# A change to a kernel

A Trainium2 kernel in raw Bass. Each change is traced through the code before it is run; then its result is given, and at the end why.

## The inputs

From the reference program:

~~~python
kernel_name = 'mk_xattn_seq_d1_seqx_r2_027cd3'
~~~

The reference program's inputs, by name, type and shape:

~~~text
x: float32 [8, 224, 512]
ctx_1024: float32 [8, 750, 512]
mask_BxS_bf0: bool [8, 224]
L0_xattn_sa_wqkv: float32 [512, 1536]
L0_xattn_sa_wproj: float32 [512, 512]
L0_xattn_sa_bproj: float32 [512]
L0_xattn_ed_wkv: float32 [512, 1024]
L0_xattn_ed_wq: float32 [512, 512]
L0_xattn_ed_wproj: float32 [512, 512]
L0_xattn_ed_bproj: float32 [512]
L0_xattn_ff_w1: float32 [512, 2048]
L0_xattn_ff_b1: float32 [2048]
L0_xattn_ff_w2: float32 [2048, 512]
L0_xattn_ff_b2: float32 [512]
L0_xattn_ln1_g: float32 [512]
L0_xattn_ln1_b: float32 [512]
L0_xattn_ln2_g: float32 [512]
L0_xattn_ln2_b: float32 [512]
L0_xattn_ln3_g: float32 [512]
L0_xattn_ln3_b: float32 [512]
~~~

## The kernel

This version passes the check below. Parts that the changes do not touch are left out, as marked.

~~~python
from contextlib import ExitStack
import concourse.bass as bass
from concourse import mybir
ALU = mybir.AluOpType
ACT = mybir.ActivationFunctionType
AX_X = mybir.AxisListType.X
F32 = mybir.dt.float32
F32R = mybir.dt.float32r
U8 = mybir.dt.uint8
P = 128
LN_EPS = 1e-5
CTX_TILES = 6
MASKED = -1e30
HI, LO = 0, 1
PASSES = ((HI, HI), (HI, LO), (LO, HI))
class WeightSplitter:
    def __init__(self, units, stage, landed, hi_done, lo_done):
        self.units, self.stage, self.landed = units, stage, landed
        self.hi_done, self.lo_done = hi_done, lo_done
    def load(self, sp, first=0, last=None):
        depth = len(self.stage)
        for n, (src, _, _) in list(enumerate(self.units))[first:last]:
            if n >= depth:
                sp.wait_ge(self.lo_done, n - depth + 1)
            sp.dma_start(self.stage[n % depth], src).then_inc(self.landed[n % depth], 16)
    def round_hi(self, act, n):
        depth = len(self.stage)
        _, dst, view = self.units[n]
        act.wait_ge(self.landed[n % depth], 16 * (n // depth + 1))
        act.copy(dst[:, HI], view(self.stage[n % depth])).then_inc(self.hi_done, 1)
    def keep_lo(self, eng, n):
        _, dst, view = self.units[n]
        eng.wait_ge(self.hi_done, n + 1)
        eng.tensor_tensor(dst[:, LO], view(self.stage[n % len(self.stage)]), dst[:, HI].bitcast(F32),
                          ALU.subtract).then_inc(self.lo_done, 1)
# ... lines 36 to 46 left out
class LayerNorm:
    def __init__(self, name, sem, sb, part, tiles, neg_half, offset):
        self.part, self.tiles, self.neg_half = part, tiles, neg_half
# ... lines 50 to 53 left out
        self.stats_done = sem(f"{name}_stats_done")
        self.aggr_done = sem(f"{name}_aggr_done")
        self.eps_done = sem(f"{name}_eps_done")
        self.rstd_done = sem(f"{name}_rstd_done")
        self.xhat_done = sem(f"{name}_xhat_done")
    def statistics(self, dve, t, src):
# ... lines 60 to 103 left out
    def wait_psum(self, eng, key):
        bank, n = self.place[key]
        eng.wait_ge(self.psum[bank], n + 1)
# ... lines 107 to 120 left out
def feed_forward(nc, top, cn, at, ps, weights, ctx_tokens, x, ff_w1, ff_b1, ff_w2, ff_b2, ed_bproj, ln_params, next_weights,
                 x_cols, cols, ffn_out):
    B, T, C = x.shape
    FF = ff_w1.shape[1]
    KT, HT, CH = C // P, FF // P, FF // C
# ... lines 126 to 135 left out
    def sem(name):
        return top.enter_context(nc.semaphore("ff_" + name))
# ... lines 138 to 154 left out
    x_landed, bias_landed = sem("x_landed"), sem("bias_landed")
    ln = LayerNorm("ln", sem, sb, P, 2, cn["neg_half"], 164352)
    xT_psum, xf_ready = sem("xT_psum"), sem("xf_ready")
    xhi_done, xlo_done = sem("xhi_done"), sem("xlo_done")
    h_psum, y_psum = sem("h_psum"), sem("y_psum")
    relu_done, hhi_done, hlo_done, y_done = (sem(n) for n in ("relu_done", "hhi_done", "hlo_done", "y_done"))
    y_stored = [sem(f"y_stored{i}") for i in range(2)]
    bias_ready, vec_landed, vec_psum, columns_ready = (
        sem(n) for n in ("bias_ready", "vec_landed", "vec_psum", "columns_ready"))
    cols_written, cols_stored = sem("cols_written"), sem("cols_stored")
# ... lines 165 to 173 left out
    ws = WeightSplitter(units, stage, [sem(f"w_landed{i}") for i in range(3)], sem("w_hi"), sem("w_lo"))
# ... lines 175 to 194 left out
    def sync(sp):
# ... lines 196 to 219 left out
        sp.wait_ge(ws.lo_done, len(units) - 2)
        sp.dma_start(cols["tile"], x_cols[0]).then_inc(cols["landed"], 16)
# ... lines 222 to 224 left out
    def gpsimd(pool):
# ... lines 226 to 230 left out
        pool.memset(cn["neg_half"][:], -0.5).then_inc(ready, 1)
        pool.memset(cn["one"][:], 1.0).then_inc(ready, 1)
        pool.wait_ge(ready, 4)
        ln.inverse_root(pool, 0)
        pool.wait_ge(ws.lo_done, 1)
        ws.keep_lo(pool, 1)
        for g in range(len(groups)):
            following = groups[g + 1] if g < LAST else ()
            for m in range(HT):
                i = HT * g + m
                pool.wait_ge(hhi_done, i + 1)
                pool.tensor_tensor(hT[:, LO, m % RING, 0:width(g)], hrelu[i % 2][:, 0:width(g)],
                                   hT[:, HI, m % RING, 0:width(g)].bitcast(F32), ALU.subtract).then_inc(hlo_done, 1)
# ... lines 244 to 247 left out
    def scalar(act):
        def prepare(h):
            for k in range(KT):
# ... lines 251 to 253 left out
                act.activation(xT_f32[:, k, place(h)], ps_x[:, k], ACT.Identity, bias=cn["columns"][:, 5 * KT + k:5 * KT + k + 1],
                               scale=cn["columns"][:, 4 * KT + k:4 * KT + k + 1]).then_inc(xf_ready, 1)
# ... lines 256 to 258 left out
        act.copy(cn["columns"][:], ps_h[0][:, 0:6 * KT + HT]).then_inc(columns_ready, 1)
# ... lines 260 to 280 left out
    def vector(dve):
        def normalise(h):
            dve.wait_ge(x_landed, 16 * h + 16)
            for t in range(2):
                ln.statistics(dve, t, xin[:, t])
# ... lines 286 to 295 left out
        def split(h, tiles_of):
            for k in tiles_of:
                dve.wait_ge(xf_ready, KT * h + k + 1)
                dve.tensor_copy(xT[:, HI, k, place(h)], xT_f32[:, k, place(h)]).then_inc(xhi_done, 1)
                dve.wait_ge(xhi_done, KT * h + k + 1)
                dve.tensor_tensor(xT[:, LO, k, place(h)], xT_f32[:, k, place(h)], xT[:, HI, k, place(h)].bitcast(F32),
                                  ALU.subtract).then_inc(xlo_done, 1)
        normalise(0)
        ws.keep_lo(dve, 0)
        split(0, range(KT))
        dve.wait_ge(ws.lo_done, 2)
        ws.keep_lo(dve, 2)
# ... lines 308 to 311 left out
        for g in range(len(groups)):
            following = groups[g + 1] if g < LAST else ()
            for m in range(HT):
                i = HT * g + m
                dve.wait_ge(relu_done, i + 1)
                dve.tensor_copy(hT[:, HI, m % RING, 0:width(g)], hrelu[i % 2][:, 0:width(g)]).then_inc(hhi_done, 1)
                for u in rounded_behind(g, m):
                    ws.keep_lo(dve, u)
# ... lines 320 to 334 left out
    def result(pe, g, c, of):
        pe.wait_ge(hlo_done, HT * g + KT * c + KT)
        if g == 0:
            pe.wait_ge(ws.lo_done, split_units[2, c])
# ... lines 339 to 347 left out
    def tensor(pe):
        def transposes(h):
# ... lines 350 to 352 left out
            for k in range(KT):
                for t in range(2):
                    if k == 0:
                        pe.wait_ge(ln.xhat_done, 2 * h + t + 1)
                    mm = pe.transpose(ps_x[:, k, P * t:P * (t + 1)], xhat[:, t, P * k:P * (k + 1)], cn["ident"][:])
                mm.then_inc(xT_psum, 1)
        def hidden(g, c):
            if c == 0 and g > 0:
                pe.wait_ge(xlo_done, KT * (groups[g][-1] + 1))
            if g == 0:
                pe.wait_ge(ws.lo_done, split_units[1, c])
# ... lines 364 to 374 left out
        pe.wait_ge(cn["ident_ready"], 4)
        transposes(0)
        pe.wait_ge(vec_landed, 16 * 7)
        pe.transpose(ps_h[0][:, 0:6 * KT + HT], vec_rows[:], cn["ident"][0:6 * KT + HT, 0:6 * KT + HT])\
# ... lines 379 to 400 left out
    return Stage(sync, gpsimd, scalar, vector, tensor, last={"tensor": last_result, "vector": last_add, "sync": last_store}, done={
        "weights": (ws.lo_done, len(units)), "hidden": (hlo_done, HT * len(groups)), "results": (y_done, TILES),
        "stored_0": (y_stored[0], 8 * TILES), "stored_1": (y_stored[1], 8 * TILES)})
def xattn_kernel(nc, x, ctx_in, mask, wqkv, wproj, bproj, ed_wkv, ed_wq, ed_wproj, ed_bproj,
                 ff_w1, ff_b1, ff_w2, ff_b2, ln1_g, ln1_b, ln2_g, ln2_b, ln3_g, ln3_b, out):
    B, T, C = x.shape
    FF = ff_w1.shape[1]
    KT = C // P
    ffn_out = nc.dram_tensor("ffn_out", (B * T, C), F32, kind="Internal").ap()
    res_out = nc.dram_tensor("res_out", (B, T, C), F32, kind="Internal").ap()
    q2_out = nc.dram_tensor("q2_out", (B, 2, KT, P, T), F32, kind="Internal").ap()
    col_rows = nc.dram_tensor("x_cols", (KT, P, B * T), F32, kind="Internal").ap()
    x_cols = col_rows.rearrange("k p (b t) -> b p k t", t=T)
    with ExitStack() as top:
        cn = {
            "ident": top.enter_context(nc.sbuf_tensor("ident", [P, P], F32)),
            "columns": top.enter_context(nc.sbuf_tensor("columns", [P, 6 * KT + FF // P], F32)),
            "one": top.enter_context(nc.sbuf_tensor("one", [P, 1], F32)),
# ... lines 419 to 425 stand in the diff
                "dram": col_rows, "landed": top.enter_context(nc.semaphore("cols_landed"))}
        base = nc.sbuf_base
        def at(name, shape, dt, offset):
            return nc.alloc_sbuf_tensor_at(name, shape, dt, offset=base + offset)
        w_c = at("w_c", [P, 2, KT, C], F32R, 22528)
        w_d = at("w_d", [P, 2, KT, C], F32R, 88064)
        ctx_ln = LayerNorm("ctx_ln", lambda n: top.enter_context(nc.semaphore(n)), at,
                           ctx_in.shape[1] // CTX_TILES, CTX_TILES, cn["neg_half"], 87616)
        sa_weights = {"q": w_a, "k": w_b, "v": w_c, "p": w_d}
        sources = {"q": wqkv[:, 0:C], "k": wqkv[:, C:2 * C], "v": wqkv[:, 2 * C:3 * C], "p": wproj}
        next_weights = [u for n in "qkvp" for u in weight_halves(sources[n], sa_weights[n], 32 if n in "qk" else None)]
        pair = top.enter_context(nc.psum_tensor("ps_pair", [P, 2, 512], F32))
        ps = [pair[:, 0], pair[:, 1], *(top.enter_context(nc.psum_tensor(f"ps_{i}", [P, 512], F32))[:] for i in range(2, 8))]
        ff = feed_forward(nc, top, cn, at, {"pair": pair[:], "all": ps}, [w_a, w_b, w_c, w_d], ctx_tokens, x, ff_w1, ff_b1, ff_w2,
# ... lines 440 to 446 stand in the diff
        with nc.Block() as block:
            @block.sync
            def _(sp):
                ff.sync(sp)
                for stage, *item in plan:
                    if stage != "ff":
                        (sa if stage == "sa" else ca).sync(sp, tuple(item))
# ... lines 454 to 457 left out
            def _(pool):
                ff.gpsimd(pool)
                for stage, *item in plan:
                    if stage != "ff":
                        (sa if stage == "sa" else ca).gpsimd(pool, tuple(item))
            @block.scalar
            def _(act):
                ff.scalar(act)
                for stage, *item in plan:
                    if stage != "ff":
                        (sa if stage == "sa" else ca).scalar(act, tuple(item))
            @block.vector
            def _(dve):
                ff.vector(dve)
                for stage, *item in plan:
                    if stage != "ff":
                        (sa if stage == "sa" else ca).vector(dve, tuple(item))
                    else:
                        ff.last["vector"](dve)
            @block.tensor
            def _(pe):
                ff.tensor(pe)
                for stage, *item in plan:
                    if stage != "ff":
# ... lines 482 to 490 stand in the diff
def turned_rest(m, a):
    return ("T_rest", 0, m, a)
def keys_of(G, a):
    return [("K", G, a, part) for part in range(2)]
def values_of(t):
    return [("V", 0, t, part) for part in range(2)]
def scores_of(first, last):
# ... lines 498 to 525 stand in the diff
    start = other.index(FIRST_IN_TURN)
    early = [item for slot in EARLY.values() for item in slot]
    assert set(early) >= set(other[:start])
    items = []
    for item in plan_self_attention(B):
        if item[0] == "other_stage":
            items += [("ca",) + o for o in EARLY.get(item[1:], ())]
        else:
            items.append(("sa",) + item)
    behind = items.index(("sa", "T_split", 0, 1)) + 1
    items[behind:behind] = [("ff", "last")]
    return items + [("ca",) + o for o in other[start:]]
class Stage:
# ... lines 539 to 542 left out
    def wait(self, eng, *names):
        for name in names:
            what, n = self.done[name]
            if name in ("outputs", "queries", "values"):
                what.wait_psum(eng, n)
            else:
                eng.wait_ge(what, n)
LAG = 2
ROUNDED = "TRQKY"
# ... lines 552 to 559 stand in the diff
    def after(name, b, m):
        read = [] if name == "P" else [(name + "_read", b, m)]
        rest = {"P": [("P_add", b, m)], "V": [], "R": [("R_split", b, m)]}.get(name, [("split", name, b, m)])
        if (name, m) == ("P", 1):
            rest += [("variance", b), ("finish", b)]
        if (name, m) == ("Y", 3):
# ... lines 566 to 574 stand in the diff
        items += [("T", 0, m), ("T_split", 0, m)]
    items.append(("load_columns", 1))
    for name, m in (("Q", 0), ("K", 0), ("Q", 1), ("K", 1), ("V", 0), ("V", 1)):
        read, rest = after(name, 0, m)
        items += [(name, 0, m)] + read + rest
        if (name, m) == ("K", 1):
            items.append(("masks", 0))
    for n in range(slots):
# ... lines 583 to 596 left out
            reads[n + 1].append(("sums_read", G))
            rests[n + 1].append(("scale", G))
            reads[n + 2].append(("scale_hi", G))
            rests[n + 2].append(("scale_lo", G))
        if b >= B - 1:
            items.append(("other_stage", n - 16 * B, BEFORE))
# ... lines 603 to 609 stand in the diff
            read, rest = after(name, c, m)
            reads[n + 1] += read
            rests[n + 1] += rest
        if b + 1 < B:
            if i in (3, 4):
                items.append(("T", b + 1, i - 3))
                rests[n + 1].append(("T_split", b + 1, i - 3))
            if i == 6 and b + 2 < B:
# ... lines 618 to 624 stand in the diff
        if n in Y_WEIGHTS:
# ... lines 626 to 649 stand in the diff
    H, HD, GH = 16, 32, 4
    TQ = T // 2
    SCALE = float(C) ** -0.5
    STACK = {"Q": (HI, LO, HI), "K": (HI, HI, LO)}
    KS = 3 * HD
    STACKED = 16 * 3
    TILES = 3
    def sem(name):
        return top.enter_context(nc.semaphore("sa_" + name))
    def sb(name, shape, dt, offset):
        return at("sa_" + name, shape, dt, offset)
    res = sb("res", [TQ, 2, C], F32, 153600)
    wy = sb("w_y", [P, 2, KT, C], F32R, 104448)
    fin = sb("fin", [TQ, 2, C], F32, 132096)
    bias = sb("bias", [TQ, C], F32, 136192)
    rhat = sb("rhat", [TQ, 2, C], F32, 128000)
    xT = sb("xT", [P, 2, KT, T], F32R, 6144)
    rT = sb("rT", [P, 2, KT, T], F32R, 120832)
    f32 = sb("f32", [P, TILES, C], F32, 0)
    rows = sb("rows", [P, 2, 2, 2, T], F32R, 13312)
    stack = {n: sb(f"{n}_stack", [KS, H, T], F32R, offset) for n, offset in (("Q", 38912), ("K", 53248))}
    v = sb("v", [TQ, 2, C], F32, 138240)
# ... lines 672 to 684 left out
    tin = cols["tile"]
    ctx = ctx_tokens[0:ctx_in.shape[1] // CTX_TILES]
    ps_s, ps_t, ps_o, ps_acc = ps[0:2], ps[2:4], ps[4:6], ps[6:8]
    ln2 = LayerNorm("ln2", sem, sb, TQ, 2, cn["neg_half"], 87424)
    mask_landed, res_landed, fin_landed, bias_landed = (
        sem(n) for n in ("mask_landed", "res_landed", "fin_landed", "bias_landed"))
    stacked = {n: [sem(f"{n}_stacked{m}") for m in range(KT)] for n in "QK"}
    causal_ready, mask_ready, mask_half, masks_ready, bias_added = (
        sem(n) for n in ("causal_ready", "mask_ready", "mask_half", "masks_ready", "bias_added"))
    s_psum, max_done, inv_done, recip_done = (sem(n) for n in ("s_psum", "max_done", "inv_done", "recip_done"))
    exp_done, t_psum, o_psum, rinvT_done, probT_done = (
        sem(n) for n in ("exp_done", "t_psum", "o_psum", "rinvT_done", "probT_done"))
    of_done, ohi_done, olo_done = sem("of_done"), sem("ohi_done"), sem("olo_done")
    t_read, hi_done, thi_done = sem("t_read"), sem("hi_done"), sem("thi_done")
# ... lines 699 to 708 stand in the diff
        if item[0] in ROUNDED:
            tile[item] = len(tile) % TILES, len(tile) // TILES
        if item[0] == "split":
            hi_count[item[1:]] = len(hi_count) + 1
        if item[0] in ("T_split", "R_split"):
            thi_count[(item[0][0],) + item[1:]] = len(thi_count) + 1
    last_of_x = {b: [i for i in plan if i[0] in ("Q", "K", "V") and i[1] == b][-1] for b in range(B)}
    def bank(item):
        return banks.bank(("sa",) + item)
    def wait_psum(eng, item):
        banks.wait_psum(eng, ("sa",) + item)
    def wait_read(eng, item):
        banks.wait_read(eng, ("sa",) + item)
# ... lines 722 to 731 left out
    def rounded(item, half):
        name, b, m = item
        if name in ("T", "R"):
            return (xT if name == "T" else rT)[:, half, 2 * m:2 * m + 2, :]
        return yT[:, half, m, :] if name == "Y" else rows[:, "QK".index(name), half, m % 2, :]
# ... lines 737 to 739 left out
    def load_mask(sp, b):
        sp.dma_start(mask_u8[:], mask[b].partition_broadcast(TQ)).then_inc(mask_landed, 16)
# ... lines 742 to 744 left out
        sp.dma_start(fin[:], tokens(ffn_tokens, b)).then_inc(fin_landed, 16)
    def sync(sp, item):
        name = item[0]
        if name == "start":
            ff.wait(sp, "hidden")
            load_mask(sp, 0)
# ... lines 751 to 758 stand in the diff
            sp.dma_start(tin, x_cols[b]).then_inc(cols["landed"], 16)
        if name == "split" and item[1] in "QK":
            _, n, b, m = item
            wait_tile_read(sp, item[1:])
            if b > 0:
                sp.wait_ge(s_psum, 16 * (b - 1) + GH * m + GH)
            for c, half in enumerate(STACK[n]):
                sp.dma_start(stack[n][HD * c:HD * (c + 1), GH * m:GH * (m + 1), :].bitcast(F32),
                             rounded(item[1:], half).bitcast(F32)).then_inc(stacked[n][m], 16)
# ... lines 768 to 770 left out
        if name == "load_residual":
            if item[1] == 0:
                ff.wait(sp, "stored_0", "stored_1")
                sp.dma_start(bias[:], bproj.partition_broadcast(TQ)).then_inc(bias_landed, 16)
# ... lines 775 to 783 left out
            if item[1] > 0:
                sp.wait_ge(res_stored, 16 * item[1])
            load_ffn(sp, item[1])
        if name == "store_queries":
            b = item[1]
            wait_tile_read(sp, ("Y", b, KT - 1))
# ... lines 790 to 803 stand in the diff
    def gpsimd(pool, item):
        name = item[0]
        if name == "start":
            ff.wait(pool, "hidden")
            pool.memset(causal[:], 0.0).then_inc(causal_ready, 1)
            pool.wait_ge(causal_ready, 1)
            pool.affine_select(out=causal[:], in_=causal[:], compare_op=ALU.is_ge, fill=MASKED, base=0,
                               pattern=[[TQ, 2], [-1, T]], channel_multiplier=1).then_inc(causal_ready, 1)
            pool.wait_ge(causal_ready, 2)
        if name == "split":
# ... lines 814 to 816 left out
            if n in "QK" and G >= 2:
                pool.wait_ge(stacked[n][(G - 2) % KT], STACKED * ((G - 2) // KT + 1))
            if n == "Y" and m == 0 and b > 0:
                pool.wait_ge(y_stored, 32 * b)
            split_exactly(pool, cn["one"], rounded(item[1:], HI), rounded(item[1:], LO), f_tile(item[1:]),
# ... lines 822 to 832 left out
                pool.wait_ge(bias_landed, 16)
            pool.wait_ge(res_landed, 16 * (b + 1))
            for t in range(2):
                pool.tensor_tensor(res[:, t], res[:, t], bias[:], ALU.add).then_inc(bias_added, 1)
        if name == "variance":
# ... lines 838 to 844 stand in the diff
        if name == "finish":
            b = item[1]
            pool.wait_ge(fin_landed, 16 * (b + 1))
            for t in range(2):
                wait_read(pool, ("P", b, t))
            pool.tensor_tensor(fin[:], res[:], fin[:], ALU.add).then_inc(fin_done, 1)
    def scalar(act, item):
# ... lines 852 to 865 left out
        if name == "scale_hi":
            G = item[1]
            act.wait_ge(of_done, G + 1)
            if G % KT == 0 and G > 0:
                wait_psum(act, ("P", G // KT - 1, 1))
            act.copy(oT[:, HI, G % KT], of[:, G % 2]).then_inc(ohi_done, 1)
# ... lines 872 to 879 stand in the diff
            act.wait_ge(cols["landed"], 16 * (b + 1))
            wait_tile_free(act, item)
            for k in range(2):
                ins = act.activation(f_tile(item)[:, k], tin[:, 2 * m + k], ACT.Identity,
                                     bias=cn["columns"][:, KT + 2 * m + k:KT + 2 * m + k + 1],
                                     scale=cn["columns"][:, 2 * m + k:2 * m + k + 1])
# ... lines 886 to 888 left out
        name, item = name[0], (name[0],) + item[1:]
        a = ps_acc[bank(item)]
        wait_psum(act, item)
        if name == "V":
# ... lines 893 to 898 left out
        if name == "R":
            m = item[2]
            for k in range(2):
                gain = 2 * KT + 2 * m + k
                ins = act.activation(f_tile(item)[:, k], a[:, T * k:T * (k + 1)], ACT.Identity,
                                     bias=cn["columns"][:, gain + KT:gain + KT + 1],
                                     scale=cn["columns"][:, gain:gain + 1])
        elif name in ("Q", "Y"):
            ins = act.mul(f_tile(item), a[:, 0:T], SCALE)
        elif name == "K":
            ins = act.copy(f_tile(item), a[:, 0:T])
        ins.then_inc(banks.read[bank(item)], 1)
    def vector(dve, item):
# ... lines 912 to 947 left out
        if name == "scale_lo":
            G = item[1]
            dve.wait_ge(ohi_done, G + 1)
            dve.tensor_tensor(oT[:, LO, G % KT], of[:, G % 2], oT[:, HI, G % KT].bitcast(F32),
                              ALU.subtract).then_inc(olo_done, 1)
        if name in ("T_split", "R_split"):
# ... lines 954 to 958 left out
            else:
                wait_read(dve, what)
                if what[1] > 0 and what[2] == 0:
                    wait_psum(dve, ("Y", what[1] - 1, KT - 1))
            dve.tensor_copy(rounded(what, HI), f_tile(what)).then_inc(thi_done, 1)
            dve.wait_ge(thi_done, thi_count[what])
            dve.tensor_tensor(rounded(what, LO), f_tile(what), rounded(what, HI).bitcast(F32),
                              ALU.subtract).then_inc(tile_read[tile[what][0]], 1)
        if name == "keep_y":
            ws.keep_lo(dve, item[1])
        if name == "P_add":
# ... lines 970 to 974 left out
            dve.tensor_tensor(res[:, t], ps_acc[bank(what)][0:TQ, :], res[:, t], ALU.add)\
                .then_inc(banks.read[bank(what)], 1)
            wait_read(dve, what)
            ln2.statistics(dve, t, res[:, t])
        if name == "variance":
            ln2.variance(dve, item[1])
        if name == "normalise":
            _, b, t = item
            if b > 0 and t == 0:
                wait_psum(dve, ("R", b - 1, 1))
            ln2.normalise(dve, b, t, res[:, t], rhat[:, t])
        if name == "next_statistics":
            t = item[1]
# ... lines 988 to 994 stand in the diff
        name = item[0]
        if name == "score":
            n = item[1]
            b, h = n // H, n % H
            if h % GH == 0:
                for q in "QK":
# ... lines 1001 to 1003 left out
            for q in range(2):
                mm = pe.matmul(ps_s[n % 2][0:TQ, T * q:T * q + TQ * (q + 1)],
                               stack["Q"][:, h, TQ * q:TQ * (q + 1)], stack["K"][:, h, 0:TQ * (q + 1)],
# ... lines 1007 to 1017 left out
        if name == "value":
# ... lines 1019 to 1022 left out
            else:
                ff.wait(pe, "results")
# ... lines 1025 to 1027 left out
            if g == 0:
                for t in range(2):
                    wait_read(pe, ("V", b, t))
# ... lines 1031 to 1037 left out
        if name not in ("Q", "K", "V", "P", "R", "Y"):
# ... lines 1039 to 1041 left out
        banks.wait_free(pe, ("sa",) + item)
        if name == "R":
# ... lines 1044 to 1049 left out
        elif name in ("Q", "K", "Y"):
            src, wt = (rT, wy) if name == "Y" else (xT, w[name.lower()])
            if m == 0 and name != "K":
                for half in range(2):
                    wait_tile_read(pe, ("R" if name == "Y" else "T", b, half))
            mm = product(pe, a[:, 0:T], lambda c, k: wt[:, c, k, P * m:P * (m + 1)],
                         lambda c, k: src[:, c, k, :])
        else:
            src, wt = (xT, w["v"]) if name == "V" else (oT, w["p"])
# ... lines 1059 to 1062 left out
        mm.then_inc(banks.psum[bank(item)], 1)
    return Stage(sync, gpsimd, scalar, vector, tensor, done={
                     "outputs": (banks, ("sa", "P", B - 1, 1)), "queries": (banks, ("sa", "Y", B - 1, KT - 1)),
                     "values": (banks, ("sa", "V", B - 1, 1)), "masked": (masks_ready, B),
                     "query_stacks": (stacked["Q"][KT - 1], STACKED * B), "key_stacks": (stacked["K"][KT - 1], STACKED * B), "maxima": (max_done, H * B), "probabilities": (probT_done, H * B),
                     "scaled": (of_done, KT * B), "value_products": (o_psum, KT * B), "results": (fin_done, B),
                     "results_stored": (res_stored, 16), "queries_stored": (y_stored, 32)})
SLOTS = 12
# ... lines 1071 to 1078 left out
def plan_cross_attention(B):
    NG = 4 * B
    items, late = [], []
    for s in range(-1, NG + 4):
        g, b = s % 4, s // 4
        fill = {i: [] for i in range(SLOTS)}
        def put(slots, item, there):
            for part, i in enumerate(slots):
                if there:
                    fill[i].append(item + (part,))
        keys, now = 0 <= s < NG, 0 <= b < B
        if g == 0:
            put((0, 0, 1, 1), ("E", b - 2, 0), 0 <= b - 2 < B - 1)
            put((2, 3), ("K", s, 0), keys)
            put((4, 5), ("K", s, 1), keys)
            put((7, 9), ("V", b, 0), now)
        elif g == 1:
            put((0, 1), ("K", s, 0), keys)
            put((2, 3), ("K", s, 1), keys)
            put((4, 5), ("V", b, 1), now and b > 0)
            put((6, 6, 7, 7), ("E", b - 2, 1), 0 <= b - 2 < B - 2)
            put((8, 9), ("V", b, 2), now)
        elif g == 2:
            put((0, 1), ("K", s, 0), keys)
            put((2, 3), ("K", s, 1), keys)
            put((5, 6), ("V", b, 3), now)
            put((8, 9), ("V", b, 4), now)
        else:
            put((0, 1), ("K", s, 0), keys)
            put((2, 3), ("K", s, 1), keys)
            put((4, 5), ("V", b, 5), now)
            for n in range(8):
                if b + 1 < B:
                    fill[4 + n].append(("T", b + 1, n % 4, n // 4))
        for i, c, m, part in LAST_E.get(s - NG, ()):
            fill[i].append(("E", B - c, m, part))
        for i in range(SLOTS):
# ... lines 1116 to 1123 left out
            items += fill[i]
            items += late
            late = [("T_rest",) + item[1:4] for item in fill[i] if item[0] == "T"]
            items += [(item[0] + "_rest",) + item[1:3] for item in fill[i] if item[0] + str(item[3]) in ("K1", "E3")]
# ... lines 1128 to 1157 left out
def cross_attention(nc, top, cn, at, ps, banks, plan, wk, wv, ctx_tile, ctx_landed, ln, sa, ctx_in, ed_wproj, res_out, q2_out,
                    out):
    B, T, C = out.shape
    J = ctx_in.shape[1]
    KT = C // P
    HD, GH = 32, 4
    H = C // HD
    TQ = T // 2
    NT = CTX_TILES
    JT = J // NT
    JH = J // 2
    JP = JH + 1
    STACK_Q, STACK_K = (HI, LO, HI), (HI, HI, LO)
# ... lines 1171 to 1174 left out
    def sem(name):
        return top.enter_context(nc.semaphore("ca_" + name))
    def sb(name, shape, dt, offset):
        return at("ca_" + name, shape, dt, offset)
    wp_tiles = [sb("wp_0", [P, 3, C], F32, 116736), sb("wp_3", [P, 1, C], F32, 36224)]
# ... lines 1180 to 1186 left out
    v = [sb(f"v_{i}", [JT, NT, C], F32, offset) for i, offset in enumerate((88064, 104448))]
    probT = [sb(f"probT_{i}", [P, GH, 2, T], F32, offset) for i, offset in enumerate((152576, 159744, 122880))]
    partial = sb("partial", [JT, GH, T], F32, 130048)
    ones = sb("ones", [JT, HD], F32, 5888)
# ... lines 1191 to 1193 left out
    oT = [sb(f"oT_{i}", [P, KT, T], F32, offset) for i, offset in enumerate((100352, 133632))]
    res = sb("res", [TQ, 2, C], F32, 0)
    ps_p, ps_s, ps_o, ps_acc = ps[0:2], ps[2:5], ps[5], ps[6:8]
    shift = sb("shift", [JT, NT], F32, 6112)
    res_landed, wp_landed, out_stored = sem("res_landed"), sem("wp_landed"), sem("out_stored")
    k_stacked = [sem(f"k_stacked{g}") for g in range(KT)]
    q_stacked = [sem(f"q_stacked{g}") for g in range(KT)]
    m_stacked, constants_ready = sem("m_stacked"), sem("constants_ready")
    s_psum, s_read, neg_done, d_psum = sem("s_psum"), sem("s_read"), sem("neg_done"), sem("d_psum")
    p_psum, exp_done, value_done = sem("p_psum"), sem("exp_done"), sem("value_done")
    partial_done, o_read, inv_done = sem("partial_done"), sem("o_read"), sem("inv_done")
    khi_done, mhi_done, xhi_done, xlo_done, shift_done = (
        sem(n) for n in ("khi_done", "mhi_done", "xhi_done", "xlo_done", "shift_done"))
    s_place = score_numbers(plan)
    ident = cn["ident"]
    def acc_of(*product):
        return ps_acc[banks.bank(("ca",) + product)]
    def acc_psum(*product):
        return banks.psum[banks.bank(("ca",) + product)]
    def acc_read(*product):
        return banks.read[banks.bank(("ca",) + product)]
    def wait_acc_psum(eng, *product):
        banks.wait_psum(eng, ("ca",) + product)
    def wait_acc_read(eng, *product):
        banks.wait_read(eng, ("ca",) + product)
    def tokens(a, b):
        return a[b].rearrange("(t p) c -> p t c", p=TQ)
    def context_low(eng, b, m, a):
        wait_acc_read(eng, "T", b, m, a)
        eng.tensor_tensor(xT[:, LO, m, a, 0:JH], xT_f32[:, m, a, 0:JH],
                          xT[:, HI, m, a, 0:JH].bitcast(F32), ALU.subtract).then_inc(xlo_done, 1)
    def sums_of(G, pair):
        return SUMS * G + 2 * pair + 1
    def by_vector(G, u):
        return u // GH in VECTOR_SUMS.get(KT * B - G, ())
    def sync(sp, item):
        name = item[0]
        if name == "weights":
            sa.wait(sp, "queries")
# ... lines 1233 to 1235 left out
        if name == "queries":
            G = item[1]
            b, g = G // KT, G % KT
            if G == 0:
                sa.wait(sp, "outputs", "scaled")
            if g == 0:
                what, n = sa.done["queries_stored"]
# ... lines 1243 to 1245 left out
            for c, half in enumerate(STACK_Q):
                sp.dma_start(q_stack[HD * c:HD * (c + 1), GH * g:GH * (g + 1), :].bitcast(F32),
                             q2_out[b, half, g].rearrange("(j d) t -> d j t", d=HD)).then_inc(q_stacked[g], 16)
        if name == "K_rest" and item[2] == 1:
            G = item[1]
            g = G % KT
            for a in range(2):
                wait_acc_read(sp, "K", G, a)
            if G == 0:
                sa.wait(sp, "value_products", "maxima")
            if G >= KT:
                sp.wait_ge(p_psum, UNITS * (G - KT + 1))
            for c, half in enumerate(STACK_K):
                sp.dma_start(k_stack[HD * c:HD * (c + 1), GH * g:GH * (g + 1)].bitcast(F32),
                             keys[:, half].bitcast(F32)).then_inc(k_stacked[g], 16)
        if name == "M":
# ... lines 1262 to 1264 left out
            for half in (HI, LO):
                sp.dma_start(q_stack[KS + half:KS + half + 1, GH * g:GH * (g + 1), :].bitcast(F32),
                             mrow[:, half].bitcast(F32)).then_inc(m_stacked, 16)
        if name == "context":
            _, b, a = item
            wait_acc_psum(sp, "T", b - 1, KT - 1, a)
            half = slice(NT // 2 * a, NT // 2 * (a + 1))
            sp.dma_start(xs[:, half], ctx_in[b].rearrange("(p t) c -> p t c", t=NT)[:, half]).then_inc(ctx_landed, 16)
        if name == "result":
# ... lines 1274 to 1276 left out
            what, n = sa.done["results_stored"]
            sp.wait_ge(what, n * (b + 1))
            if b == 0:
                what, n = sa.done["queries_stored"]
# ... lines 1281 to 1285 left out
            sp.dma_start(tokens(out, b)[:, m], res[:, m]).then_inc(out_stored, 16)
        if name == "store":
            b = item[1]
            for m in range(2):
                wait_acc_read(sp, "E", b, m)
            sp.dma_start(tokens(out, b), res[:]).then_inc(out_stored, 16)
# ... lines 1292 to 1298 stand in the diff
            what, n = sa.done["queries_stored"]
            pool.wait_ge(what, n * B)
            sa.wait(pool, "maxima", "value_products")
            pool.memset(ones[:], 1.0).then_inc(constants_ready, 1)
            pool.wait_ge(constants_ready, 2)
            pool.memset(k_stack[KS:KM].bitcast(F32), 1.0).then_inc(constants_ready, 1)
            pool.wait_ge(constants_ready, 3)
        if name == "sum" and not by_vector(*item[1:]):
            _, G, u = item
            pair, total = u // GH, partial[:]
            half = lambda a: probT[pair][0:JT, :, a]
            if G == 0 and pair == 0:
                what, n = sa.done["results_stored"]
                pool.wait_ge(what, n * B)
            pool.wait_ge(exp_done, UNITS * G + u + 1)
            if pair == 0:
                if G >= 1:
                    pool.wait_ge(d_psum, G)
                pool.tensor_tensor(total, half(0), half(1), ALU.add).then_inc(partial_done, 1)
            else:
                for a in range(2):
                    pool.wait_ge(partial_done, sums_of(G, pair - 1) + a)
                    pool.tensor_tensor(total, total, half(a), ALU.add).then_inc(partial_done, 1)
        if name == "T_rest" and item[1] > 0:
            context_low(pool, *item[1:])
        if name == "statistics" and item[2] == NT - 1:
            ln.inverse_root(pool, item[1])
    def scalar(act, item):
        name = item[0]
        if name == "prob":
# ... lines 1329 to 1334 left out
            if (G, u) == (0, 0):
                sa.wait(act, "results")
                what, n = sa.done["queries_stored"]
# ... lines 1338 to 1346 left out
        if name == "M":
# ... lines 1348 to 1351 left out
            else:
                what, count = sa.done["queries_stored"]
                act.wait_ge(what, count * B)
            act.copy(mrow[:, HI], ps_s[n % 3][0:GH, 0:T]).then_inc(mhi_done, 1)
        if name not in ("K", "V", "T"):
            return
        if name in ("K", "V") and item[-1] == 0:
# ... lines 1359 to 1362 left out
        if name == "K":
# ... lines 1364 to 1366 left out
            act.copy(keys[:, HI, a], acc[:, 0:JP]).then_inc(khi_done, 1)
        if name == "V":
            _, b, t, _ = item
            act.copy(v[b % 2][:, t], acc[0:JT, :]).then_inc(acc_read(*product), 1)
        if name == "T":
            _, b, m, a = item
            if (b, m, a) == (0, 0, 0):
                sa.wait(act, "values", "masked", "query_stacks", "key_stacks")
            act.activation(xT[:, HI, m, a, 0:JH], acc[:, 0:JH], ACT.Identity,
                           bias=cn["columns"][:, 3 * KT + m:3 * KT + m + 1],
                           scale=cn["columns"][:, 2 * KT + m:2 * KT + m + 1]).then_inc(xhi_done, 1)
            act.activation(xT_f32[:, m, a, 0:JH], acc[:, 0:JH], ACT.Identity,
                           bias=cn["columns"][:, 3 * KT + m:3 * KT + m + 1],
                           scale=cn["columns"][:, 2 * KT + m:2 * KT + m + 1]).then_inc(acc_read(*product), 1)
    def vector(dve, item):
# ... lines 1382 to 1403 left out
        if name == "statistics":
            _, b, tile = item
            if tile == 0:
                dve.wait_ge(ctx_landed, 32 * b + 16)
            ln.statistics(dve, tile, xs[:, tile])
            if tile == NT - 1:
                ln.variance(dve, b)
        if name == "offset":
# ... lines 1412 to 1414 left out
        if name == "M":
            G, n = item[1], s_place[item]
            dve.wait_ge(mhi_done, G + 1)
            dve.tensor_tensor(mrow[:, LO], ps_s[n % 3][0:GH, 0:T], mrow[:, HI].bitcast(F32),
                              ALU.subtract).then_inc(s_read, 1)
        if name == "D":
# ... lines 1421 to 1425 left out
            if G == 0:
                what, n = sa.done["results_stored"]
# ... lines 1428 to 1434 left out
        if name == "K_rest":
            _, G, a = item
            dve.wait_ge(khi_done, 2 * G + a + 1)
            dve.tensor_tensor(keys[:, LO, a], acc_of("K", G, a)[:, 0:JP], keys[:, HI, a].bitcast(F32),
                              ALU.subtract).then_inc(acc_read("K", G, a), 1)
# ... lines 1440 to 1452 left out
    def tensor(pe, item):
        name = item[0]
        if name == "prob":
            _, G, u = item
            n, h, pair = UNITS * G + u, GH * (G % KT) + u % GH, u // GH
            if n == 0:
                sa.wait(pe, "maxima")
# ... lines 1460 to 1470 left out
        if name == "score":
# ... lines 1472 to 1477 left out
            if n == 0:
                sa.wait(pe, "probabilities", "scaled")
# ... lines 1480 to 1483 left out
        if name == "value":
# ... lines 1485 to 1490 left out
            wait_acc_read(pe, "V", b, 2 * pair + 1)
# ... lines 1492 to 1519 left out
        if name == "T" or item[-1] == 0:
            banks.wait_free(pe, ("ca",) + product)
        if name == "K":
            _, G, a, part = item
# ... lines 1524 to 1529 left out
        if name == "V":
            _, b, t, part = item
# ... lines 1532 to 1541 left out
        if name == "E":
            _, b, m, part = item
            if (b, m, part) == (0, 0, 0):
                pe.wait_ge(wp_landed, 32)
            if m == 0:
                pe.wait_ge(o_read, KT * b + part + 1)
# ... lines 1548 to 1573 left out
~~~

## The check

Each version is built for the chip and then run in the instruction-level simulator with its race detector on. The run must end, and the outputs must be finite and agree with the reference within bounds. A version can fail by a data race, a semaphore race, a deadlock, NaN or inf, wrong values, a read of memory that it has not written, or a refusal by the build. The simulator fills memory that was never written with NaN and refuses most reads of bytes that still belong to an earlier tile. The race detector takes semaphore waits and drains, with what follows from them, as order. Queue order serves between TensorE's matmuls and transposes, except in the row-tile case below; on another engine it does not order a compute instruction's write after an earlier compute instruction's read, whatever the distance. It also counts as data races, when nothing orders them, two engines on one PSUM bank and 32-partition quadrant, reads included; two matmuls from different row tiles of one tiling mode into one bank and quadrant; and two Pool instructions in which different Q7 cores both read or both write the same 16 partitions, the cores being counted from each operand's start partition. A wait on an engine's compute instruction covers its earlier compute instructions. Most reads of SBUF or PSUM bytes last written under another tensor's name are refused, padding included.

## Change 1, to the kernel above

~~~diff
--- before.py
+++ after.py
@@ -419,7 +419,10 @@
             "neg_half": top.enter_context(nc.sbuf_tensor("neg_half", [P, 8], F32)),
             "ident_ready": top.enter_context(nc.semaphore("ident_ready")),
         }
-        w_a, w_b = (top.enter_context(nc.sbuf_tensor(f"w_{n}", [P, 2, KT, C], F32R)) for n in "ab")
+        w_a = top.enter_context(nc.sbuf_tensor("w_a", [P, 2, KT, C], F32R))
+        w_b_place = nc.sbuf_base
+        w_b = top.enter_context(nc.sbuf_tensor("w_b", [P, 2, KT, C], F32R))
+        w_staged = nc.alloc_sbuf_tensor_at("w_staged", [P, 2, KT, C], F32, offset=w_b_place)
         ctx_tokens = top.enter_context(nc.sbuf_tensor("ctx_tokens", [P, CTX_TILES, C], F32))
         ctx_landed = top.enter_context(nc.semaphore("ctx_landed"))
         cols = {"tile": ctx_tokens[:, 0:2].rearrange("p a c -> p (a c)")[:, 0:KT * T].rearrange("p (k t) -> p k t", k=KT),
@@ -440,7 +443,7 @@
                           ff_b2, ed_bproj, (ln1_g, ln1_b, ln2_g, ln2_b, ln3_g, ln3_b), next_weights, x_cols, cols, ffn_out)
         plan = plan_attention(B)
         banks = Banks(plan, *([top.enter_context(nc.semaphore(f"acc_{n}{i}")) for i in range(2)] for n in ("psum", "read")))
-        sa = self_attention(nc, top, cn, at, ps, banks, [i[1:] for i in plan if i[0] == "sa"], sa_weights, ctx_tokens, ctx_landed,
+        sa = self_attention(nc, top, cn, at, ps, banks, [i[1:] for i in plan if i[0] == "sa"], sa_weights, w_staged, ctx_tokens, ctx_landed,
                             ctx_ln, ctx_in, x, x_cols, cols, mask, bproj, ed_wq, ed_wkv, ff, ffn_out, res_out, q2_out)
         ca = cross_attention(nc, top, cn, at, ps, banks, [i[1:] for i in plan if i[0] == "ca"], w_a, w_b, ctx_tokens, ctx_landed,
                              ctx_ln, sa, ctx_in, ed_wproj, res_out, q2_out, out)
@@ -482,9 +485,12 @@
                         (sa if stage == "sa" else ca).tensor(pe, tuple(item))
                     else:
                         ff.last["tensor"](pe)
-NEXT_CONTEXT = [(-2, 6), (-1, 4), (-1, 5)]
-NEXT_MEASURED = {1: (0,), 2: (1,), 7: (2,), 9: (3,), 10: (4, 5)}
-NEXT_NORMALISED = {12: (0, 1), 13: (2,), 14: (3,), 15: (4, 5)}
+NEXT_CONTEXT = [-26, -31, -29]
+NEXT_MEASURED = {-26: (2,), -25: (3,), -24: (4,), -23: (5,), -21: (0,), -20: (1,)}
+LAST_MEASURED = 1
+NEXT_NORMALISED = {-18: (0,), -17: (1,), -16: (2,), -15: (3,), -14: (4,), -13: (5,)}
+STAGED_NEXT = -17
+NEXT_ROUNDED_AT = [-11, -10, -9, -8]
 BEFORE, BEHIND = 0, 1
 def turned(m, a):
     return ("T", 0, m, a)
@@ -498,28 +504,32 @@
     return [("score", 0, u) for u in range(first, last)]
 FIRST_IN_TURN = ("score", 0, 0)
 EARLY = {
-    (-10, BEHIND): [("pad",)],
-    (-2, BEHIND): [turned(0, 0)],
-    (-1, BEFORE): [turned_rest(0, 0)],
-    (-1, BEHIND): [turned(1, 0)],
-    (0, BEFORE): [turned_rest(1, 0)],
-    (0, BEHIND): [turned(2, 0)],
-    (1, BEFORE): [turned_rest(2, 0)],
-    (1, BEHIND): [turned(3, 0)],
-    (2, BEFORE): [turned_rest(3, 0), ("context", 1, 0)],
-    (2, BEHIND): [turned(0, 1)],
-    (3, BEFORE): [turned_rest(0, 1), turned(1, 1), ("K", 0, 0, 0)],
-    (4, BEFORE): [turned_rest(1, 1), ("K", 0, 0, 1), turned(2, 1)],
-    (4, BEHIND): [("K_rest", 0, 0), turned_rest(2, 1)],
-    (5, BEHIND): [turned(3, 1), ("context", 1, 1)],
-    (6, BEFORE): [turned_rest(3, 1), ("queries", 0), *values_of(0)],
-    (7, BEFORE): keys_of(0, 1),
-    (9, BEHIND): [("K_rest", 0, 1)],
-    (11, BEHIND): values_of(1),
-    (13, BEHIND): [("statistics", 1, 0), ("statistics", 1, 1)],
-    (14, BEHIND): [("statistics", 1, 2), ("statistics", 1, 3)],
-    (15, BEHIND): [*keys_of(1, 0), ("statistics", 1, 4), ("statistics", 1, 5), ("K_rest", 1, 0), *keys_of(1, 1), ("K_rest", 1, 1),
-                   ("queries", 1), ("ones",), ("weights",)],
+    (-12, BEHIND): [("pad",), turned(0, 0)],
+    (-11, BEFORE): [turned_rest(0, 0)],
+    (-11, BEHIND): [turned(1, 0)],
+    (-10, BEFORE): [turned_rest(1, 0)],
+    (-10, BEHIND): [turned(2, 0)],
+    (-9, BEFORE): [turned_rest(2, 0)],
+    (-9, BEHIND): [turned(3, 0)],
+    (-8, BEFORE): [turned_rest(3, 0), ("context", 1, 0)],
+    (-8, BEHIND): [turned(0, 1)],
+    (-7, BEFORE): [turned_rest(0, 1)],
+    (-7, BEHIND): [turned(1, 1)],
+    (-6, BEFORE): [turned_rest(1, 1)],
+    (-6, BEHIND): [turned(2, 1)],
+    (-5, BEFORE): [turned_rest(2, 1)],
+    (-5, BEHIND): [turned(3, 1)],
+    (-4, BEFORE): [turned_rest(3, 1), ("context", 1, 1)],
+    (-4, BEHIND): keys_of(0, 0),
+    (-3, BEHIND): [("K_rest", 0, 0)],
+    (1, BEHIND): keys_of(0, 1),
+    (2, BEHIND): [("K_rest", 0, 1)],
+    (6, BEFORE): [("queries", 0), *values_of(0)],
+    (7, BEFORE): values_of(1),
+    (11, BEHIND): keys_of(1, 0),
+    (12, BEHIND): [("K_rest", 1, 0), ("statistics", 1, 0), ("statistics", 1, 1)],
+    (13, BEHIND): [*keys_of(1, 1), ("statistics", 1, 2), ("statistics", 1, 3)],
+    (15, BEHIND): [("K_rest", 1, 1), ("statistics", 1, 4), ("statistics", 1, 5), ("queries", 1), ("ones",), ("weights",)],
 }
 def plan_attention(B):
     other = plan_cross_attention(B)
@@ -552,8 +562,10 @@
 FILLS = {0: [("Y", -2, 1)], 1: [("Y", -2, 2)], 2: [("V", 0, 0)], 3: [("V", 0, 1)], 4: [("Y", -2, 3)], 5: [("P", -1, 0)],
          6: [("Q", 1, 0)], 7: [("P", -1, 1)], 8: [("K", 1, 0)], 9: [("Q", 1, 1)], 10: [("K", 1, 1)], 11: [("Q", 1, 2)],
          12: [("K", 1, 2), ("R", -1, 0)], 13: [("Q", 1, 3), ("R", -1, 1)], 14: [("K", 1, 3)], 15: [("Y", -1, 0)]}
-LAST_FILLS = {0: [("Y", -2, 1)], 1: [("Y", -2, 2)], 2: [("Y", -2, 3)], 4: [("P", -1, 0)], 5: [("P", -1, 1)],
+LAST_FILLS = {0: [("Y", -2, 3)], 4: [("P", -1, 0)], 5: [("P", -1, 1)],
               10: [("R", -1, 0), ("R", -1, 1)], 12: [("Y", -1, 0)], 13: [("Y", -1, 1)], 14: [("Y", -1, 2), ("Y", -1, 3)]}
+LAST_BATCH_FILLS = {0: [("Y", -2, 1)], 1: [("Y", -2, 2)], 2: [("V", 0, 0)], 3: [("V", 0, 1)], 4: [("Y", -2, 3)], 5: [("P", -1, 0)],
+                    6: [("P", -1, 1)], 11: [("R", -1, 0), ("R", -1, 1)], 13: [("Y", -1, 0)], 14: [("Y", -1, 1)], 15: [("Y", -1, 2)]}
 Y_WEIGHTS = [3, 5]
 FIRST_FILLS = {0: [("Q", 0, 2)], 1: [("K", 0, 2)], 2: [("Q", 0, 3)], 3: [("K", 0, 3)]}
 def plan_self_attention(B):
@@ -566,9 +578,6 @@
             rest.append(("store_queries", b))
         return read, rest
     slots = 16 * B + 16
-    NEXT_STATISTICS = {16 * (B - 1) + i: t for i, t in NEXT_MEASURED.items()}
-    NEXT_NORMALISE = {16 * (B - 1) + i: t for i, t in NEXT_NORMALISED.items()}
-    NEXT_WEIGHTS = [16 * (B - 1) + i for i in (-1, 0, 3, 4)]
     reads, rests = ({n: [] for n in range(slots + 4)} for _ in range(2))
     items = [("start",)]
     for m in range(2):
@@ -603,7 +612,7 @@
         if n < 4:
             fill = FIRST_FILLS[n]
         else:
-            fill = [(name, b + d, m) for name, d, m in (FILLS[i] if b < B else LAST_FILLS.get(i, []))
+            fill = [(name, b + d, m) for name, d, m in (FILLS[i] if b < B - 1 else (LAST_BATCH_FILLS if b < B else LAST_FILLS).get(i, []))
                     if 0 <= b + d < B and not (name == "V" and b == 0)]
         for name, c, m in fill:
             items.append((name, c, m))
@@ -618,7 +627,7 @@
                 items.append(("load_columns", b + 2))
             if i == 14:
                 items.append(("masks", b + 1))
-        normalised = (10, 11) if b < B else (9, 9)
+        normalised = (10, 11) if b < B - 1 else (9, 10) if b < B else (9, 9)
         items += [("normalise", b - 1, t) for t in range(2) if i == normalised[t] and 0 <= b - 1 < B]
         if i == 11 and 0 <= b - 1 < B:
             items.append(("store", b - 1))
@@ -626,24 +635,25 @@
             u = Y_WEIGHTS.index(n)
             items.append(("round_y", u))
             rests[n + 1].append(("keep_y", u))
-        if n == Y_WEIGHTS[-1] + 2:
+        if n == STAGED_NEXT + 16 * B:
             items.append(("stage_next",))
         if b < B and i in (12, 15):
             items.append(("load_residual" if i == 12 else "add_bias", b))
         if b < B and i == 15:
             items.append(("load_ffn", b))
-        if n in NEXT_WEIGHTS:
-            u = NEXT_WEIGHTS.index(n)
+        left = n - 16 * B
+        if left in NEXT_ROUNDED_AT:
+            u = NEXT_ROUNDED_AT.index(left)
             items.append(("round_next", u))
             rests[n + 1].append(("keep_next", u))
-        if (b - B, i) in NEXT_CONTEXT:
-            items.append(("next_context", NEXT_CONTEXT.index((b - B, i))))
-        items += [("next_statistics", t) for t in NEXT_STATISTICS.get(n, ())]
-        items += [("next_normalise", t) for t in NEXT_NORMALISE.get(n, ())]
+        if left in NEXT_CONTEXT:
+            items.append(("next_context", NEXT_CONTEXT.index(left)))
+        items += [("next_statistics", t) for t in NEXT_MEASURED.get(left, ())]
+        items += [("next_normalise", t) for t in NEXT_NORMALISED.get(left, ())]
         if b >= B - 1:
             items.append(("other_stage", n - 16 * B, BEHIND))
     return items
-def self_attention(nc, top, cn, at, ps, banks, plan, w, ctx_tokens, ctx_landed, ctx_ln, ctx_in, x, x_cols, cols, mask, bproj,
+def self_attention(nc, top, cn, at, ps, banks, plan, w, w_staged, ctx_tokens, ctx_landed, ctx_ln, ctx_in, x, x_cols, cols, mask, bproj,
                    ed_wq, ed_wkv, ff, ffn_out, res_out, q2_out):
     B, T, C = x.shape
     KT = C // P
@@ -699,10 +709,10 @@
     tile_read = [sem(f"tile_read{i}") for i in range(TILES)]
     fin_done, res_stored, y_stored = sem("fin_done"), sem("res_stored"), sem("y_stored")
     wy_units = weight_halves(ed_wq, wy)
-    next_stage = [ctx_tokens[:, 2:4], ctx_tokens[:, 4:6]]
-    ws = WeightSplitter(wy_units, next_stage, [sem(f"w_landed{i}") for i in range(2)], sem("w_hi"), sem("w_lo"))
+    ws = WeightSplitter(wy_units, [ctx_tokens[:, 2:4], ctx_tokens[:, 4:6]], [sem(f"w_landed{i}") for i in range(2)], sem("w_hi"), sem("w_lo"))
     ws_next = WeightSplitter(weight_halves(ed_wkv[:, 0:C], w["q"], HD) + weight_halves(ed_wkv[:, C:2 * C], w["k"]),
-                             next_stage, [sem(f"wn_landed{i}") for i in range(2)], sem("wn_hi"), sem("wn_lo"))
+                             [w_staged[:, half, 2 * h:2 * h + 2] for half in (HI, LO) for h in range(2)],
+                             [sem(f"wn_landed{i}") for i in range(4)], sem("wn_hi"), sem("wn_lo"))
     first_landed = [sem("first_landed0"), sem("first_landed1"), ctx_landed]
     tile, hi_count, thi_count = {}, {}, {}
     for item in plan:
@@ -751,8 +761,8 @@
             ff.wait(sp, "weights")
             ws.load(sp)
         if name == "stage_next":
-            sp.wait_ge(ws.lo_done, 2)
-            ws_next.load(sp, 0, 2)
+            wait_psum(sp, ("K", B - 1, KT - 1))
+            ws_next.load(sp)
         if name == "load_columns":
             b = item[1]
             sp.wait_ge(t_read, 2 * b)
@@ -790,14 +800,12 @@
             for half in (HI, LO):
                 sp.dma_start(q2_out[b, half].rearrange("k p t -> p k t"), yT[:, half].bitcast(F32))\
                     .then_inc(y_stored, 16)
-        if name == "keep_next" and item[1] < 2:
-            ws_next.load(sp, item[1] + 2, item[1] + 3)
         if name == "next_context":
             part = item[1]
             if part == 0:
                 sp.wait_ge(t_read, 2 * B)
             else:
-                sp.wait_ge(ws_next.lo_done, part + 2)
+                sp.wait_ge(ws.lo_done, 2)
             sp.dma_start(ctx[:, 2 * part:2 * part + 2],
                          ctx_in[0].rearrange("(p t) c -> p t c", t=CTX_TILES)[:, 2 * part:2 * part + 2])\
                 .then_inc(first_landed[part], 16)
@@ -838,7 +846,7 @@
             ln2.inverse_root(pool, item[1])
         if name == "keep_next":
             ws_next.keep_lo(pool, item[1])
-        if name == "next_statistics" and item[1] == CTX_TILES - 1:
+        if name == "next_statistics" and item[1] == LAST_MEASURED:
             ctx_ln.inverse_root(pool, 0)
         if name == "next_normalise":
             ctx_ln.normalise(pool, 0, item[1], ctx[:, item[1]], ctx[:, item[1]])
@@ -872,8 +880,10 @@
         if name == "round_y":
             ws.round_hi(act, item[1])
         if name == "round_next":
-            if item[1] % 2 == 0:
-                wait_psum(act, ("QK"[item[1] // 2], B - 1, KT - 1))
+            if item[1] == 0:
+                wait_psum(act, ("Q", B - 1, KT - 1))
+            if item[1] >= 2:
+                act.wait_ge(ws_next.lo_done, item[1] - 1)
             ws_next.round_hi(act, item[1])
         if name == "T":
             _, b, m = item
@@ -988,7 +998,7 @@
             if t % 2 == 0:
                 dve.wait_ge(first_landed[t // 2], 16)
             ctx_ln.statistics(dve, t, ctx[:, t])
-            if t == CTX_TILES - 1:
+            if t == LAST_MEASURED:
                 ctx_ln.variance(dve, 0)
     ident = cn["ident"][0:TQ, 0:TQ]
     def tensor(pe, item):
@@ -1292,7 +1302,7 @@
     def gpsimd(pool, item):
         name = item[0]
         if name == "pad":
-            sa.wait(pool, "values")
+            sa.wait(pool, "values", "query_stacks", "key_stacks")
             pool.memset(xT[:, :, :, :, JH:JP].bitcast(F32), 0.0).then_inc(constants_ready, 1)
             pool.wait_ge(constants_ready, 1)
         if name == "ones":
~~~

### Trace

1. The hunks, in order.
   - Allocation: `w_b_place = nc.sbuf_base`, then `w_b`, then `w_staged`, an F32 alias at `w_b`'s bytes ([P, 2, KT, C]). It is passed to `self_attention`.
   - Constants: `NEXT_CONTEXT`, `NEXT_MEASURED`, `NEXT_NORMALISED`, `STAGED_NEXT` and `NEXT_ROUNDED_AT` are now counted from 16B. `LAST_MEASURED = 1`.
   - `EARLY`: cross-attention transposes move to slots -12..-4, group 0's keys to -4..2.
   - `LAST_BATCH_FILLS` is new, `LAST_FILLS` shrinks, and normalise slots change.
   - `ws_next` gets four stages in `w_staged` and four landed semaphores.
   - `stage_next` waits on K's last product and loads all four. The reload at `keep_next` goes.
   - `next_context` parts 1 and 2 wait on `ws.lo_done` 2.
   - `inverse_root` and `variance` follow tile 1.
   - `round_next` waits on Q's last product for unit 0, and on `lo_done` for units 2 and 3.
   - `pad` also waits on the query and key stacks.

2. Sizes. C = 512 is implied by `H, HD = 16, 32`, so KT = 4. `w_a` is 2·4·512·4 = 16384 bytes per partition, and so is `w_b`. `w_staged` lies exactly on `w_b`, provided `sbuf_base` is the next free offset; the existing `at` uses `base = nc.sbuf_base` the same way. No space is added.

3. Units and targets. `ws_next` has 2 halves of `w["q"]` = `w_a` and 2 halves of `w["k"]` = `w_b`. Stage n of `w_staged` is `[:, half, 2h:2h+2]`: n=0 is (HI, k 0-1), n=1 (HI, k 2-3), n=2 (LO, 0-1), n=3 (LO, 2-3). Units 0 and 1 write `w_a`, away from the stages. Unit 2 rounds from (LO, 0-1) into `w_b[:, HI, 0:2]`, which is stage 0's bytes. Unit 3 rounds from (LO, 2-3) into `w_b[:, HI, 2:4]`, stage 1's bytes. The low part of unit 2 is written to `w_b[:, LO, 0:2]`, stage 2's own bytes, element on element if `view` is the identity for K's weights, which take no HD argument in `weight_halves(ed_wkv[:, C:2 * C], w["k"])`.

4. Does unit 2's rounding overwrite stage 0 early? `if item[1] >= 2: act.wait_ge(ws_next.lo_done, item[1] - 1)`: unit 2 waits for 1, so unit 0's low part has read stage 0. Unit 3 waits for 2, so stage 1 has been read. `keep_next` runs on Pool only, hence `lo_done` counts in order. Closed.

5. Is the in-place low part legal? `keep_lo` reads `view(stage)` and `dst[:, HI].bitcast(F32)`, and writes `dst[:, LO]` on Pool. Input 0 and output coincide, elementwise. It reads `w_staged` and writes under `w_b`. The bytes read were last written by DMA under `w_staged`. Does any read occur under a wrong name? Stage 0 is read as `w_staged` before `w_b` HI overwrites it. V products of cross-attention read `w_b` HI and LO after units 2 and 3, under `w_b`. Each byte of `w_b` is rewritten. Closed for names.

6. `stage_next` waits `wait_psum(sp, ("K", B-1, KT-1))`. The slot is 16B-17, i.e. b = B-2, i = 15. The plan has `("K", 1, 3)` at FILLS 14 with b = B-2, so K of batch B-1, m = 3 is issued at 16B-18, before `stage_next` in every queue. All K products of the batch share banks counted in order, and the wait on a PE instruction covers the earlier ones. `w_b` is free. The DMA into `w_staged` overwrites it after K's last read. Q's last, `("Q", 1, 3)` at 13, is earlier still. Closed.

7. With B = 2 the indices matter: -31 gives n = 1, -29 gives n = 3, -26 gives n = 6. `Y_WEIGHTS = [3, 5]` rounds y units at n = 3 and 5, with `keep_y` at n+1 = 4 and 6. `NEXT_CONTEXT = [-26, -31, -29]`: part 0 at 16B-26, part 1 at -31, part 2 at -29. For B = 2, part 1 at n = 1 waits on SP for `ws.lo_done` 2, which comes from rests[4] and rests[6]. SP would hold there while queue items follow: stacked splits of Q and K for early slots lie on SP, `if name == "split" and item[1] in "QK"`.

8. Does that hold close a circle for B = 2? `FIRST_FILLS` puts Q 0,2 at n=0 and K 0,2 at n=1, with splits in the rests that follow. SP waits in part 1 at n = 1; K's stacks of group 2 (`K_stacked2`) are issued on SP after that. The PE needs them at score 8 (n = 8). `keep_y` 1 is on DVE at rests[6], behind slots n ≤ 6 on DVE. DVE needs scores up to about n = 5 or 6, which use groups 0 and 1. Group 1's Q and K splits come with fills before the loop, but their SP parts are emitted where `rest` is placed: `items += [(name, 0, m)] + read + rest`, before the loop. So scores 0..7 need nothing after n = 1.
   Other holds: `split` on Pool waits `if n in "QK" and G >= 2: pool.wait_ge(stacked[n][(G - 2) % KT], ...)`, which for G = 2 needs stacks of group 0 and for G = 3 of group 1; both are issued earlier. A tile rotation remains: `f_tile` has TILES = 3, and a later Q tile waits for `tile_read`, made by Pool or DVE, not SP. `rows` has m % 2 and is guarded by G-2. For G = 4 (batch 1, K at n = 8) Pool needs K's stacks of group 2, on SP after part 1; only Pool holds, which delays nothing DVE needs for `keep_y` unless DVE depends on Pool before n = 6. The first P is at n = 21. So SP is released at rests[6].

9. For B larger, say 4, part 1 falls at n = 33, after both `keep_y`; trivial. In either case parts 1 and 2 overwrite `ctx_tokens[:, 2:6]`, staged only by `ws` now, and both `ws` units are read once `lo_done` is 2. Part 0 overwrites `ctx[:, 0:2]`, which holds `cols["tile"]`; it waits for `t_read` 2·B at 16B-26. The last T is `("T", b+1, i-3)` with i = 3, 4 of b = B-2, i.e. 16B-29 and -28, before -26. `load_columns` for batch B-1 is at i = 6 of b = B-3, or before the loop for B = 2. Closed.

10. Statistics. `NEXT_MEASURED` order: tiles 2, 3, 4, 5, 0, 1. `if t % 2 == 0: dve.wait_ge(first_landed[t // 2], 16)`: tile 2 waits on index 1, tile 4 on 2, tile 0 on `ctx_landed` 16. `variance` follows tile 1, last. The later context loads wait `32 * b + 16`, unaffected. `first_landed[2]` is `ctx_landed`, since the list is `[first_landed0, first_landed1, ctx_landed]`, so part 2 increments it and tiles 2-5 before 0, 1 need index 1, 2, 0 respectively; the sentence naming tile 0 on `ctx_landed` is corrected: it waits on `first_landed0`. The cross stage's `context 1` increments `ctx_landed` at slot -8 after T 0 products, long after tile 4's wait. Closed.

11. Does `ctx_ln` number its waits by tile order? `statistics` is partly left out (lines 60 on). A count such as `stats_done >= 6` at `variance` is order-free; a count per tile is not printed. Normalising at -18..-13 is in order 0..5.

12. Cross items moved early. `T` in scalar waits `sa.wait(act, "values", "masked", "query_stacks", "key_stacks")` at slot -12 (b = B-1, i = 4).
   - "values" is V(B-1, 1): `LAST_BATCH_FILLS[3]`, slot -13, so before -12. 
   - "masked" is B masks: `("masks", b+1)` at i = 14 of b = B-2, before.
   - "query_stacks" needs SP stacks of Q m = 3, batch B-1, `("Q", 1, 3)` at 13; K m = 3 at slot -18. The stack split waits on SP `s_psum >= 16(b-1) + 4m + 4` = 16(B-1) for m = 3, reached by score n = 16(B-1)-1, slot -17. Score slots run on PE before -12.
   `stage_next` on SP sits at -17 and waits only on K at -18. `next_context` is earlier. No circle appears.

13. `EARLY` keys are `items[1:]` = (n-16B, BEFORE/BEHIND), emitted for b ≥ B-1, so -16 upward. All of -12..15 are covered, and `assert set(early) >= set(other[:start])` still rests on items: T ×8, rests, context 1 (0, 1), keys, V(0), queries 0 and 1. The old and new lists hold the same set: K_rest 0,0; 0,1; 1,0; 1,1; queries 0, 1. Values V(0), V(1) remain. Closed.

14. First product: T transposes at -12 read `ctx`, normalised on Pool at -18..-13. K of cross at -4 reads `w_a`. Are the weights rounded? `NEXT_ROUNDED_AT` -11..-8; `keep_next` in rests at -10..-7; on Pool. K_0 at -4 follows. What else PE waits for before it lies in lines 1524-1529, left out, and unchanged. Formerly `next_context` part 2 waited on SP for `ws_next.lo_done` 4.

15. Cross buffers moved earlier against self-attention. Cross `xT` and `xT_f32` lie at offsets left out (1180-1186). `pad` adds the stack waits, which suggests the bytes of `Q_stack`/`K_stack` feeders (`rows`, 13312) or self `xT` (6144). `rows` is read by stack DMAs, waited on. Self `f32` (0..6144) is used by Y and R rounding afterwards; cross `ones` (5888) and `res` (0) wait on `queries_stored`. `shift` at 6112 and cross keys at -4: `K_rest` stacking waits `sa.wait(sp, "value_products", "maxima")` at `("K_rest", 0, 1)`, item[2] == 1, now slot 2.

16. That SP wait: "maxima" is `max_done` H·B, on the last score n = 16B-1, handled on DVE in slot -1. "value_products" is `o_psum` KT·B, the last value group. Values come a few slots after probabilities; n up to 16B+3 or so. SP holding at slot 2 until then: does SP owe anything that the last value needs? Self SP items after slot 2: store at 11, queries, Y stores. Value products need `probT`, on PE, ACT and DVE; the last R, P waits come later. DVE's `K_rest` waits `khi_done`, then makes the K bank's read. At (2, BEHIND) PE has already issued the last values. The next PE cross item is V(0) at slot 6. No circle.

17. Bank order of `ps_acc`: `Banks(plan)` counts from the combined plan, so the moved products rotate with the rest. T at -12 BEHIND and its read by ACT, with `context_low` on DVE or Pool for `T_rest` (`item[1] > 0` on Pool). DVE's `T_rest` reads `xT_f32`, waits the acc read. PE waits `wait_free`. In the last batch `("V", 0, 0)` at slot -14 and `T` interleave in plan order on every queue. Closed as far as printed.

18. Does moving `("Y", -2, m)` matter? With B-1 as the last batch, `LAST_BATCH_FILLS` has Y(-2) 1, 2, 3 at 0, 1, 4, and P(-1) at 5, 6, R(-1) at 11, Y(-1) 0, 1, 2 at 13, 14, 15. In `LAST_FILLS[0]` for b = B: `("Y", -2, 3)` is Y of B-2, m = 3, the remaining one. Complete: Y 0..3 of B-2 are 13, 14, 15, then 0. For B-3, Y 0 at FILLS[15] and Y 1-3 at -2 in `LAST_BATCH_FILLS`. P(B-2) at 5, 6, normalised at 9, 10, R at 11. Q and K of batch B are absent, filtered anyway. Complete.

19. `normalise` at (9, 10) waits `variance`, pushed after P m = 1 at slot 6; rests run from 7 on. R at 11 follows `R`'s rhat wait on PE. Order holds on DVE and Pool.

20. Weighing. Staging, names, counts and plan completeness close. The riskiest new access is the DMA of stages into `w_b`'s bytes, closed by `wait_psum(sp, ("K", B - 1, KT - 1))`, and the overwrite of the stages by unit 2, closed by `act.wait_ge(ws_next.lo_done, item[1] - 1)`. What remains is unseen: cross `xT`, `xT_f32` and `keys` offsets against self buffers still live at -12 and -4. The forecast is a pass, with a race over moved cross buffers as the main doubt.

Verdict before the run: it passes the check (chance of passing: 62 in 100).

### Result

The version deadlocked.

~~~text
DeadlockException: Deadlock detected!
simulate(): machine quiescent with 22 timeline(s) still parked — deadlock:
  core 0 I-13417: parked on SemWait { wait: SyncWait { sync_type: semaphore, id: 141, ant_name: Some("acc_read1"), wait_mode: sem_ge_imm, wait_value: Some(69), wait_reg: None }, receive_overhead_ns: 29 }
  core 0 I-1874: parked on SemWait { wait: SyncWait { sync_type: semaphore, id: 141, ant_name: Some("acc_read1"), wait_mode: sem_ge_imm, wait_value: Some(71), wait_reg: None }, receive_overhead_ns: 8 }
  core 0 I-3702: parked on SemWait { wait: SyncWait { sync_type: semaphore, id: 139, ant_name: Some("acc_psum1"), wait_mode: sem_ge_imm, wait_value: Some(70), wait_reg: None }, receive_overhead_ns: 8 }
[cut]
~~~

## Trying a fix

The message, cut after three of 22 waits, shows `acc_read1` at 69 and 71 and `acc_psum1` at 70. Self "T" takes no accumulator. If B = 8 and the banks alternate, as is likely, R(B-2, 0) is product 69 of bank 1 and cross T(3, 1) product 70. Slot -5 places R 0 and R 1 by `11: [("R", -1, 0), ("R", -1, 1)]`, then `(-5, BEHIND): [turned(3, 1)]`. TensorE needs R 0's read for the third product; ScalarE waits for that product first, since R 0's read sits in `reads[n + 1]`. The 71 is likely Pool's split of Y 0. A repair must put at most one product between R 0 and its read. Moving the transpose before both R products does so and leaves R's lead over Y alone.

~~~diff
--- before.py
+++ after.py
@@ -518,6 +518,5 @@
     (-6, BEFORE): [turned_rest(1, 1)],
     (-6, BEHIND): [turned(2, 1)],
-    (-5, BEFORE): [turned_rest(2, 1)],
-    (-5, BEHIND): [turned(3, 1)],
+    (-5, BEFORE): [turned_rest(2, 1), turned(3, 1)],
     (-4, BEFORE): [turned_rest(3, 1), ("context", 1, 1)],
     (-4, BEHIND): keys_of(0, 0),
~~~

T(2, 1), T(3, 1), R 0, R 1 and the first keys now alternate banks. ScalarE reads both transposes before the R products need their banks, and reads R 0 in slot -4 before the keys reach that bank. The item set and later bank parity stay the same, and the other slots with two products show no such order. The doubt is a second fault behind this one: the long SP hold at slot 2, or a cross buffer over live self-attention bytes. Chance of passing: 71 in 100.

The patched version passed the check.

The run confirms that the order of `turned(3, 1)` against the R pair was the fault, and it showed no second one; the patched version was not run on a chip. The alternating banks and Pool's split remain guesses at left-out lines. The try's "must put at most one product between R 0 and its read" is too strict: two may stand there if ScalarE reads R 0 before it waits for T(3, 1), for example with T's read deferred behind R 0's. The patch cures the cycle and keeps every moved item. It gives up R's place before T(3,1). The R slots in `LAST_BATCH_FILLS` were another place to mend.

## Why change 1 failed

A bank's next product waits for its last holder's read, so that read must not stand behind a wait for the new product. The code's semaphores decide this. Before the change `FILLS` kept R 0 and R 1 in separate slots, with no cross transpose there. A chip would hang too (not run): the Trainium skill, "Debugging Trainium Hangs", lists unsatisfiable semaphore waits as a cause.

The trace in hindsight. Step 17 went wrong. It says that the products "interleave in plan order on every queue. Closed as far as printed", without assigning banks within a single slot. It did not set the deferred `reads[n + 1] += read` beside the `act.activation(xT_f32[:, m, a, 0:JH], ...)` that reads T at once.

Step 18 noted "R at 11" and checked only that every product was present; it did not set slot 11 beside `(-5, BEHIND)`. Step 19 looked at R only for its `rhat` order.

Step 20's main doubt, a race over cross buffers, is not what the failing run reported, and the patched version passed with those buffers where they were. Its forecast of a pass was wrong, since it took over step 17's closure.

To carry over. When a schedule change moves products that share two rotating banks, count the products issued in each slot and check that the earlier holder's read comes, on its own queue, before that queue waits for the new product or for anything that can only follow it. Deferred reads mixed with immediate ones need this check most.
